# A change to a kernel

A Trainium2 kernel in raw Bass. Each change is traced through the code before it is run; then its result is given, and at the end why.

## The inputs

From the reference program:

~~~python
kernel_name = 'mk_cond_seq_d4_seqx_r4_2608f1'
~~~

The reference program's inputs, by name, type and shape:

~~~text
x: float32 [32, 64, 256]
cond_1024: float32 [32, 256]
mask_BxS_bf0: bool [32, 64]
L0_cond_w_adaln1: float32 [512, 256]
L0_cond_b_adaln1: float32 [512]
L0_cond_w_adaln2: float32 [512, 256]
L0_cond_b_adaln2: float32 [512]
L0_cond_wq: float32 [256, 256]
L0_cond_bq: float32 [256]
L0_cond_wk: float32 [256, 256]
L0_cond_bk: float32 [256]
L0_cond_wv: float32 [256, 256]
L0_cond_bv: float32 [256]
L0_cond_wo: float32 [256, 256]
L0_cond_bo: float32 [256]
L0_cond_w1: float32 [1024, 256]
L0_cond_b1: float32 [1024]
L0_cond_w2: float32 [256, 1024]
L0_cond_b2: float32 [256]
L1_cond_norm1_w: float32 [256]
L1_cond_norm1_b: float32 [256]
L1_cond_norm2_w: float32 [256]
L1_cond_norm2_b: float32 [256]
L1_cond_adaln1_W: float32 [256, 768]
L1_cond_adaln1_b: float32 [768]
L1_cond_adaln2_W: float32 [256, 768]
L1_cond_adaln2_b: float32 [768]
L1_cond_in_proj_W: float32 [256, 1024]
L1_cond_conv_w: float32 [512, 1, 4]
L1_cond_conv_b: float32 [512]
L1_cond_x_proj_W: float32 [512, 80]
L1_cond_dt_proj_W: float32 [16, 512]
L1_cond_dt_proj_b: float32 [512]
L1_cond_A_log: float32 [512, 32]
L1_cond_Dp: float32 [512]
L1_cond_out_proj_W: float32 [512, 256]
L1_cond_w1: float32 [256, 384]
L1_cond_w2: float32 [256, 384]
L1_cond_w3: float32 [384, 256]
L2_cond_Wqkv: float32 [256, 768]
L2_cond_Wproj: float32 [256, 256]
L2_cond_bproj: float32 [256]
L2_cond_W1: float32 [256, 1024]
L2_cond_b1: float32 [1024]
L2_cond_W2: float32 [1024, 256]
L2_cond_b2: float32 [256]
L2_cond_g1: float32 [256]
L2_cond_be1: float32 [256]
L2_cond_g2: float32 [256]
L2_cond_be2: float32 [256]
L2_cond_Wada: float32 [256, 1536]
L2_cond_bada: float32 [1536]
L3_cond_adaln_mamba_w: float32 [256, 768]
L3_cond_adaln_mamba_b: float32 [768]
L3_cond_adaln_mlp_w: float32 [256, 768]
L3_cond_adaln_mlp_b: float32 [768]
L3_cond_mlp_w1: float32 [256, 512]
L3_cond_mlp_w2: float32 [256, 512]
L3_cond_mlp_w3: float32 [512, 256]
L3_cond_fwd_in_w: float32 [256, 1024]
L3_cond_fwd_xproj_w: float32 [512, 640]
L3_cond_fwd_dt_bias: float32 [512]
L3_cond_fwd_A_log: float32 [512, 64]
L3_cond_fwd_D: float32 [512]
L3_cond_fwd_out_w: float32 [512, 256]
L3_cond_bwd_in_w: float32 [256, 1024]
L3_cond_bwd_xproj_w: float32 [512, 640]
L3_cond_bwd_dt_bias: float32 [512]
L3_cond_bwd_A_log: float32 [512, 64]
L3_cond_bwd_D: float32 [512]
L3_cond_bwd_out_w: float32 [512, 256]
~~~

## The kernel

This version passes the check below. Parts that the changes do not touch are left out, as marked.

~~~python
import itertools
from contextlib import ExitStack
import numpy as np
import concourse.bass as bass
from concourse import mybir
P = 128
D = 256
KC = D // P
BATCH, SEQ = 32, 64
TOKENS = BATCH * SEQ
T = 512
NBLK = TOKENS // T
BB = T // SEQ
PAIRS = BB // 2
TT = T // P
# ... lines 16 to 18 left out
DI = 512
DC = DI // P
UN = 4
Y_ORDER = [*range(DC)]
SCALED = 3
BASE = 12
CREDIT = 16
# ... lines 26 to 37 left out
VCOL, _at = {}, 0
for _name, _n in VECTORS:
    VCOL[_name] = _at
    _at += _n
VCONV = _at
NVEC = _at + 16
SITES = [
# ... lines 45 to 57 left out
SCALE, SHIFT, GATE = range(3)
# ... lines 59 to 66 left out
DIRS = ("fwd_", "bwd_")
RUNS, STATES = 2 * NBLK, 64
STEPS = STATES * DC
SCANS = RUNS * STEPS
LOOKAHEAD = 3
RING = 4
def normalises(r):
    return r % 2 == 1 and r < RUNS - 1 or closes(r)
def closes(r):
    return r >= 2 and r % 2 == 0
def pipe_jobs(r):
    run, head = 0 <= r < RUNS, r < RUNS - 1
# ... lines 79 to 101 stand in the diff
        jobs += [("bt", 1, 4)] + [(f"dtx{t}", 1, 4) for t in range(TT)]
    return jobs
class Plan:
    def __init__(self, r):
        self.at, t = {}, 0
# ... lines 107 to 113 left out
    def read(self, name, later):
        return self.piece(name, self.at[name][1] - 1) + later
PLANS = {r: Plan(r) for r in range(-1, RUNS + 1)}
def add_steps():
# ... lines 118 to 163 stand in the diff
        self.place = {n: i + 1 for i, n in enumerate(names)}
        assert len(self.place) == len(names)
    def sem(self, name):
        assert self.names[self.next] == name, (self.names[self.next], name)
        self.next += 1
        return self.semaphore
    def count(self, block, name):
        return block * len(self.names) + (BASE + self.place[name])
    def previous(self, block, name):
        ahead = len(self.names) - self.place[name]
        assert ahead < BASE
        return block * len(self.names) + (BASE - ahead)
    def lead(self, name):
        return self.place[name]
    def before(self, block):
        return block * len(self.names) + BASE
# ... lines 180 to 238 left out
def build(nc, a, out, c_rows):
# ... lines 240 to 243 left out
    with ctx:
        def sb(name, shape, dt=f32):
            return ctx.enter_context(nc.sbuf_tensor(name, shape, dt))
        def sem(name):
            return ctx.enter_context(nc.semaphore(name))
        X = sb("x_stream", [P, KC, TOKENS])
        MOD = sb("modulation", [P, len(SITES), 3, KC, BATCH])
        VEC = sb("vectors", [P, NVEC])
        ZERO = sb("zero_col", [P, 1])
        EPSC = sb("eps_col", [P, 1])
        ONEC = sb("one_col", [P, 1])
        COND = sb("cond", [P, KC, BATCH])
        CSILU = sb("cond_silu", [P, KC, BATCH])
        IDENT = sb("ident", [P, P])
        MEAN = sb("mean_weights", [P, P])
        HMASK = sb("head_mask", [P, HPC])
        CAUSAL = sb("causal_add", [P, SEQ])
# ... lines 261 to 264 left out
        WA = sb("weights_a", [P, 6144])
        WC = sb("weights_c", [P, 15360])
        WORK = sb("work", [P, 21248])
        PS = ctx.enter_context(nc.psum_tensor("psum", [P, 8, T], f32))
        def region(base, at, *dims):
            n = int(np.prod(dims))
            v = base[:, at:at + n]
            if len(dims) == 1:
                return v
            names = "abcd"[:len(dims)]
            return v.rearrange(f"p ({' '.join(names)}) -> p {' '.join(names)}",
                               **{k: s for k, s in zip(names[1:], dims[1:])})
        H = H1 = sb("normed1", [P, KC, T])
# ... lines 278 to 282 left out
        S = region(WORK, 14336, PAIRS, HEADS, SEQ)
# ... lines 284 to 291 left out
        TMP_A = region(SCR, 1024, T)
        KEYADD = region(SCR, 0, BATCH // 2, SEQ)
        Z = region(WORK, 1024, DC, T)
        XS = region(WORK, 3072, DC, T)
# ... lines 296 to 302 left out
        BT = region(WORK, 19456, TT, 64)
# ... lines 304 to 313 left out
        CONV = KEYADD[:, :, :].rearrange("p a m -> p (a m)").rearrange("p (a m) -> p a m", a=2)
# ... lines 315 to 317 left out
        H3 = region(WORK, 0, KC, T)
        Z3, XS3 = region(WORK, 1024, DC, T), region(WORK, 3072, DC, T)
        DT3 = (region(WORK, 5120, DC, T), region(WORK, 7168, DC, T))
# ... lines 321 to 325 left out
        YT3 = region(WA, 4096, TT, DI)
        SG3 = SOFT3 = region(WA, 4096, DC, T)
        YG3 = GLU3 = region(SCR, 0, DC, T)
# ... lines 329 to 335 stand in the diff
        WQKVO = region(WA, 0, KC, 4 * D)
        W1A, W2A = region(WA, 2048, KC, MLP), region(WA, 4096, MLP // P, D)
        W1 = dict(inp=region(WC, 0, KC, 2 * DI), rank=region(WC, 2048, DC, 16), B=region(WC, 2112, DC, 32),
                  C=region(WC, 2240, DC, 32),
                  dt=region(WC, 2624, 1, 512), out=region(WC, 3136, DC, D))
        WM1 = dict(w1=region(WC, 4160, KC, 384), w2=region(WC, 4928, KC, 384), w3=region(WC, 5696, 3, D))
        W3 = dict(x=region(WC, 0, KC, DI), dt=region(WC, 1024, DC, DI), bc=region(WC, 3072, DC, P),
                  z=region(WC, 3584, KC, DI), out=(region(WC, 4608, DC, D), region(WC, 5632, DC, D)))
        WM3 = dict(w1=region(WC, 6656, KC, 512), w2=region(WC, 7680, KC, 512), w3=region(WC, 8704, 4, D))
        ADA, at = {}, 0
# ... lines 346 to 350 left out
        def vec(name, c):
            return ZERO[:, 0:1] if name is None else VEC[:, VCOL[name] + c:VCOL[name] + c + 1]
# ... lines 353 to 362 left out
        lead = [{e: Steps(sem(f"{e}_lead{l}"), n) for e, n in zip(("pe", "act", "dve"), norm_steps("lead"))}
                for l in range(3)]
        steps = []
        for l in range(3):
# ... lines 367 to 373 stand in the diff
        scan_sems = {l: {n: sem(f"{n}{l}") for n in (
            "scaled_ready",
            "input_ready",
# ... lines 377 to 489 left out
        def _(pe):
# ... lines 491 to 507 left out
            for l in range(3):
# ... lines 509 to 531 left out
                with pe.Fori(0, NBLK) as b:
# ... lines 533 to 639 left out
                    N = cfg["states"]
# ... lines 641 to 767 left out
            ss, mine = scan_sems[3], pipe["pe"]
            pe.wait_ge(dma_w[3], 16 * NW[3])
            pe.wait_ge(steps[2]["dve"].semaphore, steps[2]["dve"].before(NBLK))
# ... lines 771 to 798 stand in the diff
                    last.then_inc(mine.sem(f"{name}@{r}"), 1)
                def first(wait):
                    return lambda k: wait() if k == 0 else None
                def chunk(w, j):
                    return [w[:, k, j * P:(j + 1) * P] for k in range(KC)]
                xs = [XS3[:, k, :] for k in range(DC)]
# ... lines 805 to 867 stand in the diff
                r, n = divmod(s, STATES)
                bank = 4 + q % LOOKAHEAD
# ... lines 870 to 877 left out
                for t in range(SCALED):
                    last = nc.tensor.transpose(PS[:, bank, t * P:(t + 1) * P],
                                               UT3[:, s % 2, t, j * P:(j + 1) * P], IDENT[:, :])
# ... lines 881 to 912 stand in the diff
                        work = beside(r)
                        at = next(work)
                    while at is not None and (at <= step or step == STEPS - 1):
                        at = next(work, None)
# ... lines 917 to 919 left out
        def _(act):
            f = nc.scalar.activation
            EXP_LN, GELU, SILU = 6, 10, 18
            def tables(which):
                act.add_instruction(mybir.InstLoadActFuncSet(
                    name=nc.get_next_instruction_name(), engine=act.engine, act_func_set_id=which, ins=[], outs=[]))
            act.wait_ge(dma_cond, 16 * 2)
            f(CSILU[:, :, :], COND[:, :, :], ACT.Silu).then_inc(cond_silu_ready, 1)
# ... lines 928 to 931 left out
            f(A3[:, :, :, :], A3[:, :, :, :], ACT.Exp).then_inc(decay_exp, 1)
            act.wait_ge(mods_ready, 1)
            for l in range(3):
                st = steps[l]
                mine = st["act"]
                act.sem_inc(mine.semaphore, BASE)
                if l in MAMBA:
                    ss = scan_sems[l]
                    for n in ("scaled_ready", "decay_ready"):
                        act.sem_inc(ss[n], CREDIT)
                def square(xc, sq, done):
                    f(sq, xc, ACT.Square).then_inc(done, 1)
# ... lines 944 to 956 left out
                with act.Fori(0, NBLK) as b:
# ... lines 958 to 1010 left out
                    N = cfg["states"]
                    for d in range(2):
# ... lines 1013 to 1095 left out
                        last.then_inc(mine.sem(f"yt{d}"), 1)
                    norms(0, 6)
                    tables(SILU)
                    for j in range(cfg["hidden"]):
                        after("pe", f"gate{j}")
                        f(SG[:, j, :], PS[:, 2 * j, :], ACT.Silu).then_inc(mine.sem(f"silu{j}"), 1)
            ss, mine = scan_sems[3], pipe["act"]
            tables(EXP_LN)
            def made(engine, name):
                act.wait_ge(pipe[engine].semaphore, pipe[engine].lead(name))
            def beside(r):
                plan, run, head = PLANS[r], 0 <= r < RUNS, r < RUNS - 1
                def done(name):
                    return mine.sem(f"{name}@{r}")
                if r >= 1:
                    yield 10
                    made("pe", f"dtx3@{r - 2}")
                    act.wait_ge(ss["sum_done"], r * STATES)
                    for t in (0, 1):
                        last = f(YT3[:, t, :], PS[:, t, :], ACT.Copy)
                    last.then_inc(done("yt"), 1)
                banks = itertools.cycle((7,) if run else (4, 5, 6, 7))
                order = [job[0] for job in pipe_jobs(r)]
                bank = {name: next(banks) for name in order}
                def copy(name, dst, *free):
                    made("pe", f"{name}@{r}")
# ... lines 1122 to 1179 stand in the diff
                    made("pe", f"bt@{r}")
                    f(BT3[:, (r + 1) % 2, :, :],
                      PS[:, bank["bt"], 0:TT * STATES].rearrange("p (t n) -> p t n", t=TT),
                      ACT.Copy).then_inc(done("bt"), 1)
                    for t in (0, 1):
                        yield plan.read(f"dtx{t}", 2)
                        copy(f"dtx{t}", DTXT3[(r + 1) % 2][:, t, :])
            def decay_of(q):
                s, j = divmod(q, DC)
# ... lines 1189 to 1195 stand in the diff
                dts = DT3[r % 2][:, j, :].rearrange("p (b s) -> p b s", s=SEQ)
                f(seqs[:, :, lo:lo + SEQ - 1], dts[:, :, lo:lo + SEQ - 1], ACT.Exp,
                  scale=A3[:, r % 2, j, n:n + 1]).then_inc(ss["decay_ready"], 1)
            def scale_input(s, t):
# ... lines 1200 to 1209 left out
                else:
                    f(DIAG3[:, s % 2, :], IDENT[:, :], ACT.Copy,
                      scale=BT3[:, r % 2, t, n:n + 1]).then_inc(ss["scaled_ready"], 1)
            for _ in beside(-1):
                pass
            for q in range(-2 * DC, SCANS):
# ... lines 1216 to 1219 left out
                if q >= 0:
                    r, step = divmod(q, STEPS)
                    if step == 0:
                        work = beside(r)
                        at = next(work)
                    while at is not None and (at <= step or step == STEPS - 1):
                        at = next(work, None)
# ... lines 1227 to 1229 left out
        def _(dve):
# ... lines 1231 to 1263 left out
            for l in range(3):
# ... lines 1265 to 1307 left out
                with dve.Fori(0, NBLK) as b:
# ... lines 1309 to 1329 left out
                    def residual(name, c, bank, bias, site, tmp):
                        if site is None:
                            v.scalar_tensor_tensor(out=xblk(c), in0=PS[:, bank, :], scalar=bias, in1=xblk(c),
                                                   op0=ALU.add, op1=ALU.add).then_inc(mine.sem(name), 1)
                            return
                        v.scalar_tensor_tensor(out=seqs(tmp), in0=seqs(PS[:, bank, :]), scalar=bias,
                                               in1=mod(site, GATE, c), op0=ALU.add, op1=ALU.mult)
                        dve.drain()
                        v.tensor_tensor(xblk(c), xblk(c), tmp, ALU.add).then_inc(mine.sem(name), 1)
                        dve.drain()
# ... lines 1340 to 1378 left out
                    N = cfg["states"]
                    for d in range(2):
# ... lines 1381 to 1426 left out
                        with dve.Fori(0, N // UN) as i:
                            for k in range(UN):
                                n = i * UN + k
                                state = HSTATE[l][d][k]
                                for j in range(DC):
# ... lines 1432 to 1435 left out
                                    step = slice(None, None, -1) if d else slice(None)
# ... lines 1437 to 1443 left out
                        last.then_inc(mine.sem(f"yt{d}"), 1)
# ... lines 1445 to 1457 left out
                        for j in Y_ORDER:
                            v.tensor_tensor(HB[:, j, :], HB[:, j, :], Z[:, j, :],
                                            ALU.mult).then_inc(mine.sem(f"y{d}_{j}"), 1)
# ... lines 1461 to 1466 left out
                    for j in range(cfg["hidden"]):
                        after("pe", f"up{j}")
                        after("act", f"silu{j}")
                        v.tensor_tensor(GLU[:, j, :], SG[:, j, :], PS[:, 2 * j + 1, :],
                                        ALU.mult).then_inc(mine.sem(f"glu{j}"), 1)
                    for c in range(KC):
                        after("pe", f"down{c}")
                        residual(f"end{c}", c, c, ZERO[:, 0:1], 2 * l + 1, TMP_M)
                    dve.drain()
# ... lines 1476 to 1485 stand in the diff
                         0.0).then_inc(zeroed, 1)
            def beside(r):
                plan, run, head = PLANS[r], 0 <= r < RUNS, r < RUNS - 1
                banks = itertools.cycle((7,) if run else (4, 5, 6, 7))
# ... lines 1490 to 1496 stand in the diff
                    return mine.sem(f"{name}@{r}")
                def blk(b, c):
                    return X[:, c, b * T:(b + 1) * T]
# ... lines 1500 to 1522 stand in the diff
                    dve.wait_ge(ss["sum_done"], r * STATES)
                    for t in (2, 3):
                        last = v.tensor_copy(YT3[:, t, :], PS[:, t, :])
                    last.then_inc(done("yt"), 1)
                    for j in range(DC):
# ... lines 1528 to 1530 left out
                        v.tensor_tensor(YG3[:, j, :], PS[:, bank[f"ytb{j}"], :], Z3[:, j, :],
                                        ALU.mult).then_inc(done(f"ytb{j}"), 1)
                    for c in range(KC):
                        yield from gated(f"out{c}", f"x{c}", c, tb, 6)
                if normalises(r):
                    yield plan.read("mean", 3)
                    made("pe", f"mean@{r}")
# ... lines 1538 to 1561 stand in the diff
                        made("pe", f"up{j}@{r}")
                        made("act", f"silu_g@{r}")
                        v.tensor_tensor(GLU3[:, j, :], SG3[:, j, :], PS[:, bank[f"up{j}"], :],
                                        ALU.mult).then_inc(done(f"up{j}"), 1)
# ... lines 1566 to 1582 stand in the diff
                if head:
                    for t in (2, 3):
                        yield plan.read(f"dtx{t}", 3)
                        made("pe", f"dtx{t}@{r}")
                        v.tensor_copy(DTXT3[(r + 1) % 2][:, t, :],
                                      PS[:, bank[f"dtx{t}"], :]).then_inc(done(f"dtx{t}"), 1)
# ... lines 1589 to 1592 left out
            for q in range(SCANS):
# ... lines 1594 to 1602 left out
                v.tensor_tensor_scan(RING3[s % RING][:, j, along], DA3[:, j, along], PS[:, 4 + q % LOOKAHEAD, along],
                                     0.0, ALU.mult, ALU.add).then_inc(ss["state_ready"], 1)
# ... lines 1605 to 1608 left out
                step = q % STEPS
                if step == 0:
                    work = beside(r)
                    at = next(work)
                while at is not None and (at <= step or step == STEPS - 1):
                    at = next(work, None)
# ... lines 1615 to 1617 left out
        def _(pool):
# ... lines 1619 to 1632 left out
            for l in range(3):
# ... lines 1634 to 1641 left out
                with pool.Fori(0, NBLK) as b:
# ... lines 1643 to 1663 left out
                    N = cfg["states"]
                    if cfg["conv"]:
                        for j in range(DC):
                            pool.wait_ge(st["act"].semaphore, st["act"].count(b, f"in0_{j}"))
                            total, part = CONV[:, 0, :], CONV[:, 1, :]
# ... lines 1669 to 1675 left out
                            for shift in (1, 2, 3):
# ... lines 1677 to 1682 left out
                                if shift == 3:
                                    pool.wait_ge(st["dve"].semaphore, st["dve"].count(b, f"conv0_{j}"))
# ... lines 1685 to 1693 left out
                    for d in range(2):
                        run_c = (b * 2 + d) * (N // UN * 16) + 16
                        runc = (b * 2 + d) * (N * DC) + CREDIT
                        run = (b * 2 + d) * N + CREDIT
                        with pool.Fori(0, N // UN) as i:
                            for k in range(UN):
                                n = i * UN + k
                                if k % 2 == 0:
                                    pool.wait_ge(c_loaded[l][k // 2], run_c + i * 16)
                                pool.wait_ge(ss["state_ready"], runc + n * DC + DC)
                                state = HSTATE[l][d][k]
# ... lines 1705 to 1711 stand in the diff
                pool.wait_ge(ss["state_ready"], s * DC + DC)
# ... lines 1713 to 1718 stand in the diff
          "L1_cond_A_log", "L1_cond_out_proj_W", "L1_cond_w1", "L1_cond_w2", "L1_cond_w3", "L2_cond_Wqkv",
          "L2_cond_Wproj", "L2_cond_W1", "L2_cond_W2", "L2_cond_Wada", "L3_cond_adaln_mamba_w",
          "L3_cond_adaln_mlp_w", "L3_cond_mlp_w1", "L3_cond_mlp_w2", "L3_cond_mlp_w3", "L3_cond_fwd_in_w",
# ... lines 1722 to 1748 left out
~~~

## The check

Each version is built for the chip and then run in the instruction-level simulator with its race detector on. The run must end, and the outputs must be finite and agree with the reference within bounds. A version can fail by a data race, a semaphore race, a deadlock, NaN or inf, wrong values, a read of memory that it has not written, or a refusal by the build. The simulator fills memory that was never written with NaN and refuses most reads of bytes that still belong to an earlier tile.

## Change 1, to the kernel above

~~~diff
--- before.py
+++ after.py
@@ -79,23 +79,17 @@
     jobs = []
     if r >= 1:
         jobs += [(f"ytb{j}", 1, 4) for j in range(DC)] + [(f"out{c}", DC, 4) for c in range(KC)]
+    if normalises(r):
+        jobs += [("mean", KC, 10), ("var", KC, 4)]
     if run:
-        jobs += [("z0", KC, 4), ("z1", KC, 4)]
-    if normalises(r):
-        jobs += [("mean", KC, 4)]
-    if run:
-        jobs += [("z2", KC, 4), ("z3", KC, 4)]
-    if normalises(r):
-        jobs += [("var", KC, 4 if closes(r) else 12)]
+        jobs += [(f"z{j}", KC, 4) for j in range(DC - 1)] + [("z3", KC, 8)]
     if head:
-        jobs += [(f"in{j}", KC, 4) for j in range(DC)]
+        jobs += [(f"in{j}", KC, 4) for j in range(DC - 1)] + [("in3", KC, 4 if closes(r) else 10)]
     if closes(r):
-        jobs += [(f"gate{j}", KC, 4) for j in range(DC)]
-    jobs[-1] = (*jobs[-1][:2], 12)
-    if closes(r):
+        jobs += [(f"gate{j}", KC, 4) for j in range(DC - 1)] + [("gate3", KC, 8)]
         jobs += [(f"up{j}", KC, 4) for j in range(DC)]
     if head:
-        jobs += [(f"dt{j}", DC, 4) for j in range(DC)] + [("bc", DC, 4 if closes(r) else 10)]
+        jobs += [(f"dt{j}", DC, 5) for j in range(DC)] + [("bc", DC, 4 if closes(r) else 18)]
     if closes(r):
         jobs += [(f"down{c}", DC, 4) for c in range(KC)]
     if head:
@@ -118,46 +112,43 @@
     at = {}
     for s in range(RUNS * STATES):
         for j in range(DC):
-            step = s * DC + (12 + min(j, 2) if s % STATES == 0 else 10 + j)
-            at.setdefault(step, []).append((s, j))
+            at.setdefault(s * DC + (11 if s % STATES == 0 else 10) + j, []).append((s, j))
     return at
 ADDS = add_steps()
+SKIPS = (17, 19, 21, 23)
 def pipe_steps():
-    pe, act, dve = [], [], []
+    pe, act, dve, pool = [], [], [], []
     for r in range(-1, RUNS + 1):
         run, head = 0 <= r < RUNS, r < RUNS - 1
         pe += [f"{job[0]}@{r}" for job in pipe_jobs(r)]
-        a, v = [], []
+        a, v, g = [], [], []
         if run:
-            v += ["skip"]
+            g += ["skip0", "skip1"]
         if r >= 1:
             a += ["yt"]
             v += ["yt"] + [f"ytb{j}" for j in range(DC)] + ["out0", "x0", "out1", "x1"]
+        if normalises(r):
+            a += ["square", "var", "rstd"]
+            v += ["mean", "normed"]
+            g += ["scaled", "h"]
         if run:
-            a += ["z0", "z1"]
-        if normalises(r):
-            a += ["square"]
-            v += ["mean", "scaled", "normed", "h"]
-        if run:
-            a += ["z2", "z3"]
-        if normalises(r):
-            a += ["var", "rstd"]
+            a += [f"z{j}" for j in range(DC)] + ["silu_z"]
         if head:
-            a += [f"in{j}" for j in range(DC)]
+            a += [f"in{j}" for j in range(DC)] + ["silu_x"]
         if closes(r):
-            a += [f"gate{j}" for j in range(DC)]
+            a += [f"gate{j}" for j in range(DC)] + ["silu_g"]
             v += [f"up{j}" for j in range(DC)]
-        a += (["silu_x"] if head else []) + (["silu_z"] if run else []) + (["silu_g"] if closes(r) else [])
         if head:
-            a += ["bc", "abs", "exp", "ln", "bt", "dtx0", "dtx1"]
-            v += [f"dt{j}" for j in range(DC)] + ["soft", "product"]
+            a += [f"abs{j}" for j in range(DC)] + ["exp", "bc", "ln", "bt", "dtx0", "dtx1"]
+            v += [f"dt{j}" for j in range(DC)]
+            g += ["soft0", "soft1", "product0", "product1"]
         if closes(r):
             v += ["down0", "end0", "down1", "end1"]
         if head:
             v += ["dtx2", "dtx3"]
-        act += [f"{n}@{r}" for n in a]
-        dve += [f"{n}@{r}" for n in v]
-    return pe, act, dve
+        for to, names in ((act, a), (dve, v), (pool, g)):
+            to += [f"{n}@{r}" for n in names]
+    return pe, act, dve, pool
 class Steps:
     def __init__(self, semaphore, names):
         self.semaphore, self.names, self.next = semaphore, names, 0
@@ -329,7 +320,7 @@
         XC3, SQ3 = region(SCR, 0, KC, T), region(SCR, 1024, KC, T)
         RING3 = (region(WORK, 16384, DC, T), region(WORK, 18432, DC, T),
                  region(WC, 9728, DC, T), region(WC, 11776, DC, T))
-        RSTD3, TMP3, BCROW = region(WC, 13824, T), region(WC, 14336, T), region(WC, 14848, T)
+        BCROW = region(WC, 14848, T)
         mx = sb("row_max", [P, HEADS])
         sm = sb("row_sum", [P, PAIRS, HEADS])
         inverse = sb("row_inverse", [P, PAIRS, HEADS])
@@ -367,7 +358,7 @@
             lists = attention_steps() if l in ATTN else mamba_steps(MAMBA[l])
             steps.append({e: Steps(sem(f"{e}_steps{l}"), n)
                           for e, n in zip(("pe", "act", "dve", "pool"), lists)})
-        pipe = {e: Steps(sem(f"{e}_pipe"), n) for e, n in zip(("pe", "act", "dve"), pipe_steps())}
+        pipe = {e: Steps(sem(f"{e}_pipe"), n) for e, n in zip(("pe", "act", "dve", "pool"), pipe_steps())}
         dma_wx, dma_wz, zeroed = sem("dma_weights3_x"), sem("dma_weights3_z"), sem("decay_zeroed")
         crow_out = {l: sem(f"crow_out{l}") for l in (1, 3)}
         c_loaded = {l: [sem(f"c_loaded{l}_slot{s}") for s in range(2)] for l in (1, 3)}
@@ -771,28 +762,28 @@
             def made(engine, name):
                 pe.wait_ge(pipe[engine].semaphore, pipe[engine].lead(name))
             reader = {}
-            def claim(bank, engine, name):
-                if bank in reader:
-                    made(*reader[bank])
-                reader[bank] = (engine, name)
+            def claim(bank, *readers):
+                for engine, name in reader.get(bank, ()):
+                    made(engine, name)
+                reader[bank] = readers
             def beside(r):
                 plan, run, head = PLANS[r], 0 <= r < RUNS, r < RUNS - 1
                 banks = itertools.cycle((7,) if run else (4, 5, 6, 7))
-                def product(name, engine, weights, moving, ready=None):
+                def product(name, readers, weights, moving, ready=None):
                     bank = next(banks)
                     for k in range(len(moving)):
                         yield plan.piece(name, k)
                         if k == 0:
-                            claim(bank, engine, f"{name}@{r}")
+                            claim(bank, *readers)
                         if ready:
                             ready(k)
                         last = nc.tensor.matmul(PS[:, bank, :], weights[k], moving[k],
                                                 start=(k == 0), stop=(k == len(moving) - 1))
                     last.then_inc(mine.sem(f"{name}@{r}"), 1)
-                def turn(name, engine, ready, blocks, width=P, rows=P):
+                def turn(name, readers, ready, blocks, width=P, rows=P):
                     bank = next(banks)
                     yield plan.piece(name, 0)
-                    claim(bank, engine, f"{name}@{r}")
+                    claim(bank, *readers)
                     ready()
                     for i, ap in enumerate(blocks):
                         last = nc.tensor.transpose(PS[:, bank, i * width:(i + 1) * width], ap, IDENT[0:rows, 0:rows])
@@ -805,63 +796,65 @@
                 h = [H[:, k, :] for k in range(KC)]
                 h3 = [H3[:, k, :] for k in range(KC)]
                 nb = (r + 1) // 2 if r % 2 else r // 2 - 1
+                def by(engine, name):
+                    return (engine, f"{name}@{r}")
                 if r >= 1:
                     def sums_copied():
                         made("act", f"yt@{r}")
                         made("dve", f"yt@{r}")
                     for j in range(DC):
-                        yield from turn(f"ytb{j}", "dve", sums_copied,
+                        yield from turn(f"ytb{j}", [by("dve", f"ytb{j}")], sums_copied,
                                         [YT3[:, t, j * P:(j + 1) * P] for t in range(TT)])
                     w = W3["out"][(r - 1) % 2]
                     for c in range(KC):
-                        yield from product(f"out{c}", "dve", [w[:, k, c * P:(c + 1) * P] for k in range(DC)],
+                        yield from product(f"out{c}", [by("dve", f"x{c}")],
+                                           [w[:, k, c * P:(c + 1) * P] for k in range(DC)],
                                            [YG3[:, k, :] for k in range(DC)], lambda k: made("dve", f"ytb{k}@{r}"))
+                if normalises(r):
+                    def residual():
+                        if closes(r):
+                            made("dve", f"x1@{r}")
+                    yield from product("mean", [by("dve", "mean")], [MEAN[:, :]] * KC,
+                                       [X[:, k, nb * T:(nb + 1) * T] for k in range(KC)], first(residual))
+                    yield from product("var", [by("dve", "normed")], [MEAN[:, :]] * KC,
+                                       [SQ3[:, k, :] for k in range(KC)], first(lambda: made("act", f"square@{r}")))
                 if run:
                     def z_loaded():
                         if r > 0:
                             pe.wait_ge(dma_wz, 16 * r)
-                    for j in (0, 1):
-                        yield from product(f"z{j}", "act", chunk(W3["z"], j), h, first(z_loaded))
-                if normalises(r):
-                    def residual():
-                        if closes(r):
-                            made("dve", f"x1@{r}")
-                    yield from product("mean", "dve", [MEAN[:, :]] * KC,
-                                       [X[:, k, nb * T:(nb + 1) * T] for k in range(KC)], first(residual))
-                if run:
-                    for j in (2, 3):
-                        yield from product(f"z{j}", "act", chunk(W3["z"], j), h)
-                if normalises(r):
-                    yield from product("var", "act", [MEAN[:, :]] * KC, [SQ3[:, k, :] for k in range(KC)],
-                                       first(lambda: made("act", f"square@{r}")))
+                    for j in range(DC):
+                        yield from product(f"z{j}", [by("act", f"z{j}")], chunk(W3["z"], j), h, first(z_loaded))
                 if head:
                     def h_made():
                         if r % 2:
-                            made("dve", f"h@{r}")
+                            made("pool", f"h@{r}")
                         if r >= 0:
                             pe.wait_ge(dma_wx, 48 * (r + 1))
                     for j in range(DC):
-                        yield from product(f"in{j}", "act", chunk(W3["x"], j), h, first(h_made))
+                        yield from product(f"in{j}", [by("act", f"in{j}")], chunk(W3["x"], j), h, first(h_made))
                 if closes(r):
                     for j in range(DC):
-                        yield from product(f"gate{j}", "act", chunk(WM3["w1"], j), h3,
-                                           first(lambda: made("dve", f"h@{r}")))
+                        yield from product(f"gate{j}", [by("act", f"gate{j}")], chunk(WM3["w1"], j), h3,
+                                           first(lambda: made("pool", f"h@{r}")))
                     for j in range(DC):
-                        yield from product(f"up{j}", "dve", chunk(WM3["w2"], j), h3)
+                        yield from product(f"up{j}", [by("dve", f"up{j}")], chunk(WM3["w2"], j), h3)
                 if head:
                     for j in range(DC):
-                        yield from product(f"dt{j}", "dve", [W3["dt"][:, k, j * P:(j + 1) * P] for k in range(DC)], xs,
+                        yield from product(f"dt{j}", [by("dve", f"dt{j}")],
+                                           [W3["dt"][:, k, j * P:(j + 1) * P] for k in range(DC)], xs,
                                            first(lambda: made("act", f"silu_x@{r}")))
-                    yield from product("bc", "act", [W3["bc"][:, k, :] for k in range(DC)], xs)
+                    yield from product("bc", [by("act", "bc")], [W3["bc"][:, k, :] for k in range(DC)], xs)
                 if closes(r):
                     for c in range(KC):
-                        yield from product(f"down{c}", "dve", [WM3["w3"][:, k, c * P:(c + 1) * P] for k in range(DC)],
+                        yield from product(f"down{c}", [by("dve", f"end{c}")],
+                                           [WM3["w3"][:, k, c * P:(c + 1) * P] for k in range(DC)],
                                            [GLU3[:, k, :] for k in range(DC)], lambda k: made("dve", f"up{k}@{r}"))
                 if head:
-                    yield from turn("bt", "act", lambda: made("act", f"bc@{r}"),
+                    yield from turn("bt", [by("act", "bt")], lambda: made("act", f"bc@{r}"),
                                     [BCROW[0:64, t * P:(t + 1) * P] for t in range(TT)], STATES, STATES)
                     for t in range(TT):
-                        yield from turn(f"dtx{t}", "act" if t < 2 else "dve", lambda: made("dve", f"product@{r}"),
+                        yield from turn(f"dtx{t}", [by("act" if t < 2 else "dve", f"dtx{t}")],
+                                        lambda: made("pool", f"product1@{r}"),
                                         [SOFT3[:, j, t * P:(t + 1) * P] for j in range(DC)])
             def scan_input(q):
                 s, j = divmod(q, DC)
@@ -881,32 +874,34 @@
                 last.then_inc(ss["input_ready"], 1)
             def add_up(s, j):
                 r, n = divmod(s, STATES)
-                if n == 0:
-                    if j == 0:
-                        made("dve", f"skip@{r}")
-                        if r >= 1:
-                            made("act", f"yt@{r}")
-                            made("dve", f"yt@{r}")
-                    for t in range(TT):
-                        nc.tensor.matmul(PS[:, t, j * P:(j + 1) * P], XS3[:, j, t * P:(t + 1) * P], IDENT[:, :],
-                                         start=(j == 0), stop=False, is_transpose=True, skip_group_check=True)
+                if n == 0 and j == 0 and r >= 1:
+                    made("act", f"yt@{r}")
+                    made("dve", f"yt@{r}")
                 if j == 0:
                     pe.wait_ge(ss["prod_ready"], s + 1)
                 for t in range(TT):
                     last = nc.tensor.matmul(PS[:, t, j * P:(j + 1) * P], RING3[s % RING][:, j, t * P:(t + 1) * P],
-                                            IDENT[:, :], start=False, stop=(n == STATES - 1 and j == DC - 1),
+                                            IDENT[:, :], start=(n == 0 and j == 0),
+                                            stop=(n == STATES - 1 and j == DC - 1),
                                             is_transpose=True, skip_group_check=True)
                 if j == DC - 1:
                     last.then_inc(ss["sum_done"], 1)
+            def add_skip(r, j):
+                made("pool", f"skip{j // 2}@{r}")
+                for t in range(TT):
+                    nc.tensor.matmul(PS[:, t, j * P:(j + 1) * P], XS3[:, j, t * P:(t + 1) * P], IDENT[:, :],
+                                     start=False, stop=False, is_transpose=True, skip_group_check=True)
             for _ in beside(-1):
                 pass
             for bank in (4, 5, 6):
-                made(*reader[bank])
+                claim(bank)
             for q in range(-LOOKAHEAD, max(ADDS) + 1):
                 if q + LOOKAHEAD < SCANS:
                     scan_input(q + LOOKAHEAD)
                 for s, j in ADDS.get(q, ()):
                     add_up(s, j)
+                if q >= 0 and q % STEPS in SKIPS and q < SCANS:
+                    add_skip(q // STEPS, SKIPS.index(q % STEPS))
                 if 0 <= q < SCANS:
                     r, step = divmod(q, STEPS)
                     if step == 0:
@@ -1122,58 +1117,54 @@
                     for engine, what in free:
                         made(engine, what)
                     f(dst, PS[:, bank[name], :], ACT.Copy).then_inc(done(name), 1)
+                def gate(tensor, last, name):
+                    yield plan.read(last, 4)
+                    made("act", f"{last}@{r}")
+                    tables(SILU)
+                    f(tensor, tensor, ACT.Silu).then_inc(done(name), 1)
+                    tables(EXP_LN)
+                if normalises(r):
+                    yield plan.read("mean", 5)
+                    made("dve", f"mean@{r}")
+                    f(SQ3, XC3, ACT.Square).then_inc(done("square"), 1)
+                    yield plan.read("var", 2)
+                    made("pe", f"var@{r}")
+                    rstd = PS[:, bank["var"], :]
+                    f(rstd, rstd, ACT.Ln, bias=EPSC[:, 0:1]).then_inc(done("var"), 1)
+                    made("act", f"var@{r}")
+                    f(rstd, rstd, ACT.Exp, scale=-0.5).then_inc(done("rstd"), 1)
                 if run:
-                    for j in (0, 1):
+                    for j in range(DC):
                         yield plan.read(f"z{j}", 2)
                         copy(f"z{j}", Z3[:, j, :], *([("dve", f"ytb{j}@{r}")] if r >= 1 else []))
-                if normalises(r):
-                    yield plan.read("mean", 4)
-                    made("dve", f"mean@{r}")
-                    f(SQ3, XC3, ACT.Square).then_inc(done("square"), 1)
-                if run:
-                    for j in (2, 3):
-                        yield plan.read(f"z{j}", 2)
-                        copy(f"z{j}", Z3[:, j, :], *([("dve", f"ytb{j}@{r}")] if r >= 1 else []))
-                if normalises(r):
-                    yield plan.read("var", 2)
-                    made("pe", f"var@{r}")
-                    f(RSTD3, PS[:, bank["var"], :], ACT.Ln, bias=EPSC[:, 0:1]).then_inc(done("var"), 1)
-                    yield plan.read("var", 3)
-                    made("act", f"var@{r}")
-                    f(RSTD3, RSTD3, ACT.Exp, scale=-0.5).then_inc(done("rstd"), 1)
+                    yield from gate(Z3, "z3", "silu_z")
                 if head:
                     for j in range(DC):
                         yield plan.read(f"in{j}", 2)
                         copy(f"in{j}", XS3[:, j, :])
+                    yield from gate(XS3, "in3", "silu_x")
                 if closes(r):
                     for j in range(DC):
                         yield plan.read(f"gate{j}", 2)
                         copy(f"gate{j}", SG3[:, j, :])
-                window = (["in3"] if head else []) + (["z3"] if run else []) + (["gate3"] if closes(r) else [])
-                yield max(plan.read(name, 3) for name in window)
-                for name in window:
-                    made("act", f"{name}@{r}")
-                tables(SILU)
+                    yield from gate(SG3, "gate3", "silu_g")
                 if head:
-                    f(XS3, XS3, ACT.Silu).then_inc(done("silu_x"), 1)
-                if run:
-                    f(Z3, Z3, ACT.Silu).then_inc(done("silu_z"), 1)
-                if closes(r):
-                    f(SG3, SG3, ACT.Silu).then_inc(done("silu_g"), 1)
-                tables(EXP_LN)
-                if head:
+                    pre = DIRS[(r + 1) % 2]
+                    for j in range(DC):
+                        yield plan.read(f"dt{j}", 2)
+                        if j == 0 and closes(r):
+                            made("dve", f"up3@{r}")
+                        made("pe", f"dt{j}@{r}")
+                        f(SOFT3[:, j, :], PS[:, bank[f"dt{j}"], :], ACT.Abs,
+                          bias=vec(f"L3_cond_{pre}dt_bias", j)).then_inc(done(f"abs{j}"), 1)
+                    yield plan.read("dt3", 4)
+                    made("act", f"abs3@{r}")
+                    f(SOFT3, SOFT3, ACT.Exp, scale=-1.0).then_inc(done("exp"), 1)
                     yield plan.read("bc", 2)
                     if r >= 0:
                         act.wait_ge(crow_out[3], 16 * (r + 1))
                     copy("bc", BCROW)
-                    made("dve", f"dt3@{r}")
-                    if closes(r):
-                        made("dve", f"up3@{r}")
-                    f(SOFT3, DT3[(r + 1) % 2], ACT.Abs).then_inc(done("abs"), 1)
                     yield plan.read("bc", 4)
-                    made("act", f"abs@{r}")
-                    f(SOFT3, SOFT3, ACT.Exp, scale=-1.0).then_inc(done("exp"), 1)
-                    yield plan.read("bc", 6)
                     made("act", f"exp@{r}")
                     f(SOFT3, SOFT3, ACT.Ln, bias=ONEC[:, 0:1]).then_inc(done("ln"), 1)
                     yield plan.read("bt", 2)
@@ -1189,7 +1180,7 @@
                 r, n = divmod(s, STATES)
                 lo = 1 - r % 2
                 if n == 0 and j == 0:
-                    made("dve", f"soft@{r - 1}")
+                    made("pool", f"soft1@{r - 1}")
                 if q >= DC:
                     act.wait_ge(ss["state_ready"], q - DC + 1)
                 seqs = DA3[:, j, :].rearrange("p (b s) -> p b s", s=SEQ)
@@ -1476,10 +1467,6 @@
             ss, mine = scan_sems[3], pipe["dve"]
             def made(engine, name):
                 dve.wait_ge(pipe[engine].semaphore, pipe[engine].lead(name))
-            def sequences(ap):
-                return ap.rearrange("p c (b s) -> p c b s", s=SEQ)
-            def wide(site, kind, b):
-                return MOD[:, site, kind, :, b * BB:(b + 1) * BB].unsqueeze(3).broadcast_to([P, KC, BB, SEQ])
             def zero_first(j, d):
                 col = SEQ - 1 if d else 0
                 v.memset(DA3[:, j, :].rearrange("p (b s) -> p b s", s=SEQ)[:, :, col:col + 1],
@@ -1490,7 +1477,6 @@
                 order = [job[0] for job in pipe_jobs(r)]
                 bank = {name: next(banks) for name in order}
                 nb = (r + 1) // 2 if r % 2 else r // 2 - 1
-                site = 6 if r % 2 else 7
                 tb = (r - 1) // 2
                 pre = DIRS[(r + 1) % 2]
                 def done(name):
@@ -1500,23 +1486,12 @@
                 def gated(name, total, c, b, which):
                     yield plan.read(name, 3)
                     made("pe", f"{name}@{r}")
-                    if c > 0:
-                        made("dve", f"{total[:-1]}{c - 1}@{r}")
                     gate = MOD[:, which, GATE, c, b * BB:(b + 1) * BB].unsqueeze(2).broadcast_to([P, BB, SEQ])
-                    v.tensor_tensor(TMP3.rearrange("p (b s) -> p b s", s=SEQ),
-                                    PS[:, bank[name], :].rearrange("p (b s) -> p b s", s=SEQ), gate,
-                                    ALU.mult).then_inc(done(name), 1)
+                    product = PS[:, bank[name], :].rearrange("p (b s) -> p b s", s=SEQ)
+                    v.tensor_tensor(product, product, gate, ALU.mult).then_inc(done(name), 1)
                     yield plan.read(name, 4)
                     made("dve", f"{name}@{r}")
-                    v.tensor_tensor(blk(b, c), blk(b, c), TMP3, ALU.add).then_inc(done(total), 1)
-                if run:
-                    yield 1
-                    for j in range(DC):
-                        last = v.tensor_scalar(XS3[:, j, :], XS3[:, j, :],
-                                               vec(f"L3_cond_{DIRS[r % 2]}D", j), None, ALU.mult)
-                        if j < DC - 1:
-                            yield 2 + j
-                    last.then_inc(done("skip"), 1)
+                    v.tensor_tensor(blk(b, c), blk(b, c), PS[:, bank[name], :], ALU.add).then_inc(done(total), 1)
                 if r >= 1:
                     yield 10
                     made("pe", f"dtx3@{r - 2}")
@@ -1538,24 +1513,11 @@
                     v.tensor_tensor(XC3, X[:, :, nb * T:(nb + 1) * T],
                                     PS[:, bank["mean"], :].unsqueeze(1).broadcast_to([P, KC, T]),
                                     ALU.subtract).then_inc(done("mean"), 1)
-                    yield plan.read("mean", 7)
-                    made("act", f"square@{r}")
-                    v.tensor_tensor(sequences(XC3), sequences(XC3), wide(site, SCALE, nb),
-                                    ALU.mult).then_inc(done("scaled"), 1)
                     yield plan.read("var", 5)
                     made("act", f"rstd@{r}")
-                    made("dve", f"scaled@{r}")
-                    v.tensor_tensor(XC3, XC3, RSTD3.unsqueeze(1).broadcast_to([P, KC, T]),
+                    made("pool", f"scaled@{r}")
+                    v.tensor_tensor(XC3, XC3, PS[:, bank["var"], :].unsqueeze(1).broadcast_to([P, KC, T]),
                                     ALU.mult).then_inc(done("normed"), 1)
-                    yield plan.read("var", 6)
-                    made("dve", f"normed@{r}")
-                    if r % 2:
-                        if run:
-                            made("pe", f"z3@{r}")
-                    elif r >= 4:
-                        made("pe", f"up3@{r - 2}")
-                    v.tensor_tensor(sequences(H if r % 2 else H3), sequences(XC3), wide(site, SHIFT, nb),
-                                    ALU.add).then_inc(done("h"), 1)
                 if closes(r):
                     for j in range(DC):
                         yield plan.read(f"up{j}", 3)
@@ -1566,17 +1528,10 @@
                 if head:
                     dt = DT3[(r + 1) % 2]
                     for j in range(DC):
-                        yield plan.read(f"dt{j}", 3)
-                        made("pe", f"dt{j}@{r}")
-                        v.tensor_scalar(dt[:, j, :], PS[:, bank[f"dt{j}"], :], vec(f"L3_cond_{pre}dt_bias", j), None,
-                                        ALU.add).then_inc(done(f"dt{j}"), 1)
-                    yield plan.read("bc", 9)
-                    made("act", f"ln@{r}")
-                    v.scalar_tensor_tensor(out=dt, in0=dt, scalar=0.0, in1=SOFT3, op0=ALU.max,
-                                           op1=ALU.add).then_inc(done("soft"), 1)
-                    yield plan.read("bc", 11)
-                    made("dve", f"soft@{r}")
-                    v.tensor_tensor(SOFT3, dt, XS3, ALU.mult).then_inc(done("product"), 1)
+                        yield plan.read(f"dt{j}", 4)
+                        made("act", f"abs{j}@{r}")
+                        v.tensor_scalar(dt[:, j, :], PS[:, bank[f"dt{j}"], :], vec(f"L3_cond_{pre}dt_bias", j), 0.0,
+                                        ALU.add, ALU.max).then_inc(done(f"dt{j}"), 1)
                 if closes(r):
                     for c in range(KC):
                         yield from gated(f"down{c}", f"end{c}", c, nb, 7)
@@ -1705,7 +1660,59 @@
                                 g.tensor_tensor(state, state,
                                                 CB[l][:, k // 2, k % 2, :].unsqueeze(1).broadcast_to([P, DC, T]),
                                                 ALU.mult).then_inc(ss["prod_ready"], 1)
-            ss = scan_sems[3]
+            ss, mine = scan_sems[3], pipe["pool"]
+            def made(engine, name):
+                pool.wait_ge(pipe[engine].semaphore, pipe[engine].lead(name))
+            def sequences(ap):
+                return ap.rearrange("p c (b s) -> p c b s", s=SEQ)
+            def wide(site, kind, b):
+                return MOD[:, site, kind, :, b * BB:(b + 1) * BB].unsqueeze(3).broadcast_to([P, KC, BB, SEQ])
+            def beside(r):
+                plan, run, head = PLANS[r], 0 <= r < RUNS, r < RUNS - 1
+                nb = (r + 1) // 2 if r % 2 else r // 2 - 1
+                site = 6 if r % 2 else 7
+                halves = (slice(0, 2), slice(2, 4))
+                def done(name):
+                    return mine.sem(f"{name}@{r}")
+                if run:
+                    at = VCOL[f"L3_cond_{DIRS[r % 2]}D"]
+                    for i, two in enumerate(halves):
+                        yield 4 + 4 * i
+                        made("pe", f"bc@{r - 1}")
+                        made("pool", f"product1@{r - 1}")
+                        g.tensor_tensor(XS3[:, two, :], XS3[:, two, :],
+                                        VEC[:, at + 2 * i:at + 2 * i + 2].unsqueeze(2).broadcast_to([P, 2, T]),
+                                        ALU.mult).then_inc(done(f"skip{i}"), 1)
+                if normalises(r):
+                    yield plan.read("mean", 9)
+                    made("act", f"square@{r}")
+                    g.tensor_tensor(sequences(XC3), sequences(XC3), wide(site, SCALE, nb),
+                                    ALU.mult).then_inc(done("scaled"), 1)
+                    yield plan.read("var", 8)
+                    made("dve", f"normed@{r}")
+                    if r % 2:
+                        if run:
+                            yield plan.read("z3", 2)
+                            made("pe", f"z3@{r}")
+                    elif r >= 4:
+                        made("pe", f"up3@{r - 2}")
+                    g.tensor_tensor(sequences(H if r % 2 else H3), sequences(XC3), wide(site, SHIFT, nb),
+                                    ALU.add).then_inc(done("h"), 1)
+                if head:
+                    dt = DT3[(r + 1) % 2]
+                    for i, two in enumerate(halves):
+                        yield plan.read("bc", 7 + 4 * i)
+                        made("act", f"ln@{r}")
+                        made("dve", f"dt3@{r}")
+                        g.tensor_tensor(dt[:, two, :], dt[:, two, :], SOFT3[:, two, :],
+                                        ALU.add).then_inc(done(f"soft{i}"), 1)
+                    for i, two in enumerate(halves):
+                        yield plan.read("bc", 15 + 4 * i)
+                        made("pool", f"soft{i}@{r}")
+                        g.tensor_tensor(SOFT3[:, two, :], dt[:, two, :], XS3[:, two, :],
+                                        ALU.mult).then_inc(done(f"product{i}"), 1)
+            for _ in beside(-1):
+                pass
             for s in range(RUNS * STATES):
                 if s % 2 == 0:
                     pool.wait_ge(c_loaded[3][s // 2 % 2], 16 * (s // 4 + 1))
@@ -1713,6 +1720,14 @@
                 state = RING3[s % RING]
                 g.tensor_tensor(state, state, CB[3][:, s // 2 % 2, s % 2, :].unsqueeze(1).broadcast_to([P, DC, T]),
                                 ALU.mult).then_inc(ss["prod_ready"], 1)
+                r, n = divmod(s, STATES)
+                if n == 0:
+                    work = beside(r)
+                    at = next(work)
+                while at is not None and (at <= DC * (n + 1) or n == STATES - 1):
+                    at = next(work, None)
+            for _ in beside(RUNS):
+                pass
 _TRANSPOSED = ("L0_cond_w_adaln1", "L0_cond_w_adaln2", "L0_cond_wq", "L0_cond_wk", "L0_cond_wv",
                "L0_cond_wo", "L0_cond_w1", "L0_cond_w2")
 _PLAIN = ("L1_cond_adaln1_W", "L1_cond_adaln2_W", "L1_cond_in_proj_W", "L1_cond_x_proj_W", "L1_cond_dt_proj_W",
~~~

### Trace

1. Hunks in order.
 - `pipe_jobs`: mean and var move ahead of z0–z3, and gaps change.
 - `add_steps`: the first state adds at 11+j; `SKIPS` is added.
 - `pipe_steps`: a fourth list, for pool.
 - `RSTD3` and `TMP3` disappear; one more semaphore, `pool_pipe`.
 - PE: `claim` takes several readers; z, mean and var are reordered; `add_up` starts banks 0–3 and `add_skip` comes later.
 - Act: three separate `gate` table swaps, rstd in PSUM, abs read from PSUM.
 - `decay_of` waits for `soft1`.
 - DVE: the gated product stays in PSUM; skip, scaled, h, soft and product leave.
 - Pool: its own `beside` with those five kinds of work on SBUF.

2. Do the semaphore lists match the issue order?
 - Act issues yt, square, var, rstd, z0–z3, silu_z, in0–in3, silu_x, gate0–gate3, silu_g, abs0–abs3, exp, bc, ln, bt, dtx0, dtx1. The list reads the same.
 - Pool issues skip0, skip1, scaled, h, soft0, soft1, product0, product1, as listed.
 - DVE issues yt, ytb, out0, x0, out1, x1, mean, normed, up, dt, down/end, dtx2, dtx3, as listed.
 - The `assert` in `sem` holds, and every `made` names an existing entry.

3. Are banks 0–3 still accumulated correctly? For run r, `add_up(64r, 0)` has `start=True` in each bank t, clearing the bits of that bank and writing columns 0–127. Then j=1,2,3 with `start=False` find clear bits and overwrite, as the Trainium skill's PSUM page states for bits cleared by `first_mm`. State 0 adds at steps 11, 12, 13, 14; state 1 begins at 14, appended after (0,3). `add_skip` at 17, 19, 21, 23 then finds set bits in all four column groups and adds. The previous run's last add is at 4·63+13 = 265, step 9 of the new run. The first add at 11 waits for both yt copies. The sums are complete and in order.

4. Can step 11 block the yt copies? DVE copies after scan 10, needing `sum_done` from PE step 9. Act's exact decay lead is in left-out lines, but even a lead of 8 makes act step 10 need scan 14, whose input PE issues at the start of step 11, before its adds. No cycle forms there.

5. XS3. Pool multiplies halves at 4 and 8, after `bc@{r-1}` (the last matmul reading xs) and `product1@{r-1}`. PE reads them after `skip0` and `skip1`. The next writer is act's `in0` copy, which waits for PE `in0@r`. In the tightest run, r=0, four z jobs with gaps 4, 4, 4, 8 precede it. The start of `Plan` is left out; the z jobs and their gaps alone take 28 plan steps, likely placing in0 after step 23. PE order then covers the skip reads.

6. Normalisation. XC3: DVE `mean` writes, act squares, pool scales after `square`, DVE multiplies after `scaled` and `rstd`, pool adds the shift after `normed`. The var bank: act Ln in place, waits on itself, Exp in place, DVE reads; the claim reader is `normed`, so z0 cannot overwrite it. DVE has one PSUM input in `normed`, in `gated` and in the residual add, which is legal. Pool touches no PSUM. The fp32 PSUM writes are legal for both engines.

7. H and H3. Pool writes H after `z3@r` for odd runs. At r=-1 there is no z. PE `in` waits for pool h. H3 waits for `up3@{r-2}`; gate waits for h. YG3/GLU3 overlay XC3/SQ3: the out reads finish before DVE `mean`, because DVE waited for out1. GLU3 is written only after PE up, hence after gate and h. No unordered overwrite shows.

8. dt path. Act `abs` reads the bank, DVE waits `abs{j}`, and the bank reader is DVE dt{j}, so the two never overlap. `(x+bias)` then max 0, plus ln(1+exp(-|x+bias|)), is the same softplus. SOFT3 overlays SG3 and YT3: abs0 waits `up3` when closing, and ytb precedes dt on PE. `soft{i}` waits `ln` and `dt3`; `product{i}` waits `soft{i}`; `decay_of` waits `soft1`; the dtx turns wait `product1`. These waits also cover pool against pool, which the skill's GPSIMD page says program order alone does not always do.

9. Could cross waits deadlock inside a run? Pool at time T runs after a product needing scans up to at most T+2.
 - DVE `normed` at var+5, at least mean+15, needs scaled at mean+9, so scans to mean+11: done.
 - PE z0 at var+4 waits `normed` at var+5; DVE needs inputs through var+5 and PE has issued through var+7.
 - Act rstd at var+2 comes earlier than the passing code's Exp at var+3, with DVE still at var+5.
 - `in0`, at least 8 steps after z3, waits h at z3+2 or var+8: scans up to z3+4, available.
 - dt gap 5 covers DVE at +4. product1 at bc+19 precedes dtx0 near bc+22 in both kinds of run (18+4, or down0, down1, bt).
 - PE `add_up` for state s comes at 4s+10, while pool's waits before product s concern steps up to about 4s.
 The closing plan gains only 10 steps of gap (152 to 162), so it should still end before 256.

10. Ends and banks. In beside(-1) and beside(8) banks cycle 4–7. `claim(bank)` waits for the readers of 4, 5, 6 and leaves no reader; bank 7 keeps its own. At r=8 `ytb0` waits for yt, which waits for `sum_done` 512, after every scan. Pool runs beside(8) for scaled and h. For r=7 pool yields only 4 and 8, and the loop stops at `None`.

11. Table sets: each `gate` loads SILU and restores EXP_LN before any decay Exp. Copies between are in every set. Z3's silu comes before the next run's yt on act, so ytb sees it. The skip D columns `at+2i` match `vec(name, c)` for c=2i, 2i+1.

12. The riskiest new access is the rstd kept in the shared bank 7, closed by `claim(bank, *readers)` with reader `normed`; next is the delayed skip, closed by `made("pool", f"skip{j // 2}@{r}")`. What remains is the unseen `Plan` arithmetic and the left-out lead lines. The forecast is a pass.

Verdict before the run: it passes the check (chance of passing: 79 in 100).

### Result

The version passed the check. It also gave the right result on a Trainium2 chip.

## Why change 1 passed

A near version failed with a data race:

~~~text
PsumBankConflict: PSUM bank conflict (core 0): Activation READ(psum) and the earlier DVE READ(psum) both use PSUM bank 6, partitions 0-31, and nothing orders them: the earlier instruction is DVE instruction #1781 and engine Activation is only synchronized with DVE instructions through #1780.
[cut]
~~~

From that version to this one:

~~~diff
--- before.py
+++ after.py
@@ -90,5 +90,5 @@
         jobs += [(f"up{j}", KC, 4) for j in range(DC)]
     if head:
-        jobs += [(f"dt{j}", DC, 4) for j in range(DC)] + [("bc", DC, 4 if closes(r) else 18)]
+        jobs += [(f"dt{j}", DC, 5) for j in range(DC)] + [("bc", DC, 4 if closes(r) else 18)]
     if closes(r):
         jobs += [(f"down{c}", DC, 4) for c in range(KC)]
@@ -841,5 +841,5 @@
                 if head:
                     for j in range(DC):
-                        yield from product(f"dt{j}", [by("dve", f"dt{j}"), by("act", f"abs{j}")],
+                        yield from product(f"dt{j}", [by("dve", f"dt{j}")],
                                            [W3["dt"][:, k, j * P:(j + 1) * P] for k in range(DC)], xs,
                                            first(lambda: made("act", f"silu_x@{r}")))
@@ -1529,6 +1529,6 @@
                     dt = DT3[(r + 1) % 2]
                     for j in range(DC):
-                        yield plan.read(f"dt{j}", 3)
-                        made("pe", f"dt{j}@{r}")
+                        yield plan.read(f"dt{j}", 4)
+                        made("act", f"abs{j}@{r}")
                         v.tensor_scalar(dt[:, j, :], PS[:, bank[f"dt{j}"], :], vec(f"L3_cond_{pre}dt_bias", j), 0.0,
                                         ALU.add, ALU.max).then_inc(done(f"dt{j}"), 1)
~~~

The easiest place to break is the shared bank of `dt{j}`. PE fills it once, and two engines then read it. Act runs `ACT.Abs` on `PS[:, bank[f"dt{j}"], :]` into SOFT3, and DVE adds the bias and clips the same bytes.

The PSUM skill page states the rule: ScalarE and VectorE may not be in one bank and quadrant together, reads against reads included. Both reads being harmless to the data does not help.

In this version DVE first waits with `made("act", f"abs{j}@{r}")`. Act in turn waited on `made("pe", f"dt{j}@{r}")`, so the order is PE, Act, DVE. That chain also makes the single claim `[by("dve", f"dt{j}")]` enough: when DVE's read is done, Act's is too, and PE may refill the bank.

The near version had DVE wait only on `made("pe", f"dt{j}@{r}")`. Its claim listed both readers, which protected PE's next write but did not order one reader against the other. The message reports that gap: Activation READ and DVE READ in bank 6, with Act synchronised only through #1780 while the earlier read is #1781. In `beside(-1)` the banks cycle 4, 5, 6, 7 over mean, var, in0 to in3, then dt0, which falls on bank 6, so the pair is likely `abs0` and `dt0`; the message names no step.

The trace in hindsight. The forecast was right. Step 8 decided it: it follows PE to Act to DVE on the `dt{j}` bank and says "the two never overlap". Step 12 ranks the rstd bank and the delayed skip above this place, so the pair that broke the near version was closed but not singled out. Steps 4, 5, 9 and 12 leaned on the left-out lines of `Plan` and of the lead code; the pass settles that this schedule neither deadlocks nor loses the XS3 order in the simulator. The chip result was also right, which is a separate fact.

To carry over. When a change makes a second engine read a PSUM bank directly, check that one reader waits for the other, because a claim that waits for both protects only the next write.
